# A change to a kernel

A Trainium2 kernel in raw Bass. Each change is traced through the code before it is run; then its result is given, and at the end why.

## The inputs

The reference program's inputs, by name, type and shape:

~~~text
x: float32 [4, 256, 256]
ctx_1024: float32 [4, 256, 128]
L0_xattn_in_proj_w: float32 [256, 128]
L0_xattn_conv_w: float32 [256, 4]
L0_xattn_conv_b: float32 [256]
L0_xattn_x_proj_w: float32 [40, 256]
L0_xattn_dt_proj_w: float32 [256, 8]
L0_xattn_dt_proj_b: float32 [256]
L0_xattn_A_log: float32 [256, 16]
L0_xattn_D: float32 [256]
L0_ffn_w1: float32 [1024, 256]
L0_ffn_g1: float32 [256]
L0_ffn_w2: float32 [1024, 256]
L0_ffn_g2: float32 [256]
L0_ffn_w3: float32 [256, 1024]
L0_ffn_g3: float32 [1024]
~~~

## The kernel

This version passes the check below. Parts that the changes do not touch are left out, as marked.

~~~python
from contextlib import ExitStack
import numpy as np
import concourse.bass as bass
from concourse import mybir
ALU = mybir.AluOpType
ACT = mybir.ActivationFunctionType
AX = mybir.AxisListType.X
F32 = mybir.dt.float32
BF16 = mybir.dt.bfloat16
P = 128
B, L, DM, DI, DS, DC, DR = 4, 256, 128, 256, 16, 4, 8
D, H = 256, 1024
T = B * L
HALF = T // 2
NE = DI // P
NK = L // P
PAIRS = DS // 2
SPLIT = 3
QUAD = 32
DT_ROW = SPLIT * QUAD
XP = DT_ROW + DR
MAGIC = 12582912.0
LN_EPS, RMS_EPS, AMAX_MIN, QMAX = 1e-5, 1e-8, 1e-4, 127.0
C_CONVW, C_CONVB, C_DTB, C_ALOG, C_D, C_END = 0, 8, 10, 12, 44, 46
BANK_B, BANK_Y, BANK_T, BANK_GATE, BANK_UP = 0, 3, 4, 5, 6
BANKS_C = (2, 7)
def build(nc, params, ctx_t, in_w, xproj_w, dt_w, x, w1, w2, w3, g12, g3, out):
    with ExitStack() as stack:
        def sb(name, shape, dt=F32):
            return stack.enter_context(nc.sbuf_tensor(name, shape, dt))
        def sem(name):
            return stack.enter_context(nc.semaphore(name))
        ps = stack.enter_context(nc.psum_tensor("ps", [P, 8, 512], F32))
# ... lines 34 to 40 left out
        wq = sb("wq", [P, 3, 2048], BF16)
        g12b = sb("g12b", [P, 2, D])
        g3b = sb("g3b", [P, H])
        ident = sb("ident", [P, P])
        eye = sb("eye", [DT_ROW, QUAD], BF16)
        sel = sb("sel", [DT_ROW, QUAD, P], BF16)
# ... lines 47 to 66 left out
        hc = sb("hc", [P, 2, 2, NE, L])
        crow = sb("crow", [P, 2, 2, L])
        zhalf = sb("zhalf", [P, 8, L])
        zst = sb("zst", [P, 8, 6])
        zmv = sb("zmv", [P, 8, 2])
        zr = sb("zr", [P, 8])
        zb = sb("zb", [P, 8])
        wsum = sb("wsum", [P, 3])
        ws = sb("ws", [P, 8, 3])
        yd = sb("yd", [P, NE, L])
        x1 = sb("x1", [P, NK, D])
        st = sb("st", [P, NK, 6])
        mv = sb("mv", [P, NK, 2])
        vs = sb("vs", [P, NK])
        rr = sb("rr", [P, NK])
        amax = sb("amax", [P, NK, 2])
        am = sb("am", [P, NK, 2])
# ... lines 84 to 101 left out
        so = sb("so", [P, NK])
        hqt = sb("hqt", [P, 8, P], BF16)
        ob = sb("ob", [P, NK, D])
        sz = pos[:].rearrange("p e (c l) -> p (e c) l", l=L)
        tq = xc[:, 0, :].rearrange("p (k g d) -> p k g d", k=NK, g=2)
        hb = tmp
        hg = lo
# ... lines 109 to 122 left out
        def _(sp):
            sp.dma_start(prm[:], params).then_inc(s["ld_params"], 16)
            sp.dma_start(inw[:], in_w).then_inc(s["ld_ctx"], 16)
            sp.dma_start(ctx_sb[:], ctx_t).then_inc(s["ld_ctx"], 16)
            sp.dma_start(xin[:], x.rearrange("b (k p) d -> p b k d", p=P)).then_inc(s["ld_x"], 16)
            sp.dma_start(xpw[:], xproj_w.rearrange("(e p) r -> p e r", p=P)).then_inc(s["ld_proj"], 16)
            sp.dma_start(dtw[DT_ROW:XP, :], dt_w).then_inc(s["ld_proj"], 16)
            for n, w in enumerate((w1, w2, w3)):
                sp.dma_start(wraw[:, n, :].rearrange("p (k o) -> p k o", o=w.shape[1]),
                             w.rearrange("(k p) o -> p k o", p=P)).then_inc(s["ld_w"], 16)
            sp.dma_start(g12b[:], g12.partition_broadcast(P)).then_inc(s["ld_g"], 16)
            sp.dma_start(g3b[:], g3.partition_broadcast(P)).then_inc(s["ld_g"], 16)
            for b in range(B):
                for k in range(NK):
                    sp.wait_ge(s["out_done"], NK * b + k + 1)
                    sp.dma_start(out[b, k * P:(k + 1) * P, :], ob[:, k, :]).then_inc(stored[k], 16)
            for k in range(NK):
                sp.wait_ge(stored[k], 16 * B)
        @block.tensor
        def _(pe):
# ... lines 143 to 161 left out
            pe.wait_ge(s["consts"], 3)
            pe.matmul(ps[:, 6, 0:3], ones[:], wsum[:], start=True, stop=True).then_inc(s["wtotal_done"], 1)
            def spread_b(g):
                b, j = divmod(g, PAIRS)
                if g >= 2:
                    pe.wait_ge(s["bmul_done"], g - 1)
                for n in range(2):
                    last = pe.matmul(ps[:, BANK_B + g % 2, n * L:(n + 1) * L], sel[:, 2 * j + n, :],
                                     parts[:, b * L:(b + 1) * L], start=True, stop=True)
                last.then_inc(s["bcast_b"], 1)
            def spread_c(g):
                b, j = divmod(g, PAIRS)
                if g >= 2:
                    pe.wait_ge(s["crow_done"], g - 1)
                for n in range(2):
                    last = pe.matmul(ps[:, BANKS_C[g % 2], n * L:(n + 1) * L], sel[:, DS + 2 * j + n, :],
                                     parts[:, b * L:(b + 1) * L], start=True, stop=True)
                last.then_inc(s["bcast_c"], 1)
            def sum_states(g):
                b, j = divmod(g, PAIRS)
                pe.wait_ge(s["hc_done"], g + 1)
                if j == 0 and b:
                    pe.wait_ge(s["gate_add"], b)
                for n in range(2):
                    last = pe.matmul(ps[:, BANK_Y, :], ident[:], hc[:, g % 2, n].rearrange("p e l -> p (e l)"),
                                     start=j == 0 and n == 0, stop=j == PAIRS - 1 and n == 1)
                last.then_inc(s["y_done"], 1)
            def gate_up(b, k, hh):
                m = 2 * (NK * b + k) + hh
                pe.wait_ge(s["xq_done"], NK * b + k + 1)
                if m:
                    pe.wait_ge(s["hid_done"], m)
                if k == 0 and hh == 0:
                    pe.wait_ge(s["xq_done"], NK * (b + 1))
                for g, bank in ((0, BANK_GATE), (1, BANK_UP)):
                    for kt in range(2):
                        last = pe.matmul(ps[:, bank, :], xq[:, k, 2 * g + kt, :],
                                         wq[:, g, kt * H + hh * 512:kt * H + hh * 512 + 512],
                                         start=kt == 0, stop=kt == 1)
                last.then_inc(s["ab_done"], 1)
            def down(b, k):
                i = NK * b + k
                pe.wait_ge(s["hq_done"], i + 1)
                pe.wait_ge(s["hid_done"], 2 * NK * (b + 1))
                if i:
                    pe.wait_ge(s["hqt_done"], 2 * i)
                for r in range(2):
                    for c in range(4):
                        at = (4 * r + c) * P
                        last = pe.transpose(ps[:, BANK_GATE + r, c * P:(c + 1) * P], hg[:, k, at:at + P], ident[:])
                    last.then_inc(s["hqt_ps"], 1)
                pe.wait_ge(s["hqt_done"], 2 * i + 2)
                if k:
                    pe.wait_ge(s["out_done"], i)
                for c in range(8):
                    last = pe.matmul(ps[:, BANK_T, 0:D], hqt[:, c, :], wq[:, 2, c * D:(c + 1) * D],
                                     start=c == 0, stop=c == 7)
                last.then_inc(s["o_done"], 1)
            def ffn(b, slot):
                if slot == 0:
                    pe.wait_ge(s["gate_done"], b + 1)
                    if b:
                        pe.wait_ge(s["out_done"], NK * b)
                    for k in range(NK):
                        for e in range(NE):
                            last = pe.transpose(ps[:, BANK_T, k * D + e * P:k * D + (e + 1) * P],
                                                yd[:, e, k * P:(k + 1) * P], ident[:])
                    last.then_inc(s["yt_done"], 1)
                if slot == 2:
                    for k, bank in ((0, BANK_T), (1, BANK_GATE)):
                        pe.wait_ge(s["tq_done"], NK * b + k + 1)
                        if k == 0:
                            pe.wait_ge(s["x1_done"], b + 1)
                        elif b:
                            pe.wait_ge(s["hqt_done"], 2 * NK * b)
                        for c in range(4):
                            last = pe.transpose(ps[:, bank, c * P:(c + 1) * P],
                                                tq[:, k, c // 2, (c % 2) * P:(c % 2) * P + P], ident[:])
                        last.then_inc(s["tqt_done"], 1)
                if slot == 3:
                    if b == 0:
                        pe.wait_ge(s["wq_done"], 3)
                    gate_up(b, 0, 0)
                if slot == 4:
                    gate_up(b, 0, 1)
                    gate_up(b, 1, 0)
                if slot == 5:
                    gate_up(b, 1, 1)
                if slot == 6:
                    down(b, 0)
                if slot == 7:
                    down(b, 1)
            pe.wait_ge(s["sel_ready"], 1)
            pe.wait_ge(s["split_done"], 2)
            pe.wait_ge(s["relu_done"], 4)
            for g in range(2):
                spread_b(g)
                spread_c(g)
            spread_b(2)
            for g in range(B * PAIRS):
                b, j = divmod(g, PAIRS)
                if g + 3 < B * PAIRS:
                    spread_b(g + 3)
                if g + 2 < B * PAIRS:
                    spread_c(g + 2)
                sum_states(g)
                if b:
                    ffn(b - 1, j)
            for j in range(PAIRS):
                ffn(B - 1, j)
        @block.scalar
        def _(act):
            act.wait_ge(s["ld_params"], 16)
            act.activation(aneg[:].rearrange("p e n -> p (e n)"), prm[:, C_ALOG:C_D], ACT.Exp
                           ).then_inc(s["alog_exp"], 1)
            for h in range(2):
                for e in range(NE):
                    act.wait_ge(s["proj_done"], 2 * h + e + 1)
                    act.activation(xc[:, e, h * HALF:(h + 1) * HALF], ps[:, 2 * h + e, :], ACT.Identity,
                                   bias=prm[:, C_CONVB + e:C_CONVB + e + 1],
                                   scale=prm[:, C_CONVW + 4 * e + 3:C_CONVW + 4 * e + 4]).then_inc(s["conv_init"], 1)
# ... lines 283 to 325 left out
                                              ACT.Exp, scale=aneg[:, e, 2 * j + n:2 * j + n + 1])
                last.then_inc(s["decay_done"], 1)
            def copy_c(g):
                act.wait_ge(s["bcast_c"], g + 1)
                if g >= 2:
                    act.wait_ge(s["hc_done"], g - 1)
                act.activation(crow[:, g % 2].rearrange("p n l -> p (n l)"), ps[:, BANKS_C[g % 2], :], ACT.Copy
                               ).then_inc(s["crow_done"], 1)
            def gate_tanh(b, k, hh):
                m = 2 * (NK * b + k) + hh
                act.wait_ge(s["ab_done"], m + 1)
                if k == 0 and hh == 0:
                    act.wait_ge(s["c1_done"], b + 1)
                if m >= 2:
                    act.wait_ge(s["pm_done"], m - 1)
                act.activation(gt[:, m % 2, :], ps[:, BANK_GATE, :], ACT.Tanh, scale=c1[:, k:k + 1]
                               ).then_inc(s["gtanh_done"], 1)
            def square(b, k):
                i = NK * b + k
                act.wait_ge(s["hid_done"], 2 * (i + 1))
                if i:
                    act.wait_ge(s["ssq_done"], i)
                if b:
                    act.wait_ge(s["ms_done"], i - 1)
                act.activation(hsq[:], hb[:, k, :], ACT.Square, scale=float(H) ** -0.5,
                               accum_out=ssq[:, k:k + 1]).then_inc(s["ssq_done"], 1)
            def copy_hq(b, k):
                i = NK * b + k
                for r in range(2):
                    act.wait_ge(s["hqt_ps"], 2 * i + r + 1)
                    if i:
                        act.wait_ge(s["o_done"], i)
                    act.activation(hqt[:, 4 * r:4 * r + 4, :].rearrange("p c t -> p (c t)"), ps[:, BANK_GATE + r, :],
                                   ACT.Identity, bias=negm[:, 0:1]).then_inc(s["hqt_done"], 1)
            def ffn(b, slot):
                if slot == 4:
                    for k, bank in ((0, BANK_T), (1, BANK_GATE)):
                        act.wait_ge(s["tqt_done"], NK * b + k + 1)
                        if b:
                            act.wait_ge(s["ab_done"], 4 * b)
                        act.activation(xq[:, k].rearrange("p c t -> p (c t)"), ps[:, bank, :], ACT.Identity,
                                       bias=negm[:, 0:1]).then_inc(s["xq_done"], 1)
                    gate_tanh(b, 0, 0)
                if slot == 5:
                    gate_tanh(b, 0, 1)
                    gate_tanh(b, 1, 0)
                if slot == 6:
                    gate_tanh(b, 1, 1)
                    square(b, 0)
                if slot == 7:
                    square(b, 1)
                    copy_hq(b, 0)
                if slot == 8:
                    copy_hq(b, 1)
            for g in range(B * PAIRS):
                b, j = divmod(g, PAIRS)
                decays(g)
                if g:
                    copy_c(g - 1)
# ... lines 385 to 394 left out
                                       scale=ws[:, 1, j - 1:j]).then_inc(s["wtanh_done"], 1)
                if b >= 2:
                    ffn(b - 2, j + PAIRS)
                if b:
                    ffn(b - 1, j)
            copy_c(B * PAIRS - 1)
            ffn(B - 2, PAIRS)
            for j in range(PAIRS + 1):
                ffn(B - 1, j)
        @block.gpsimd
        def _(pool):
            pool.memset(ident[:], 0.0).then_inc(s["eye_ready"], 1)
            pool.memset(eye[:], 0.0).then_inc(s["eye_ready"], 1)
            pool.memset(ones[:], 1.0).then_inc(s["consts"], 1)
            pool.memset(decay[:, :, :, :, 0:1], 0.0).then_inc(s["consts"], 1)
            pool.wait_ge(s["eye_ready"], 2)
            pool.affine_select(out=ident[:], in_=ident[:], compare_op=ALU.not_equal, fill=1.0, base=0,
                               pattern=[[-1, P]], channel_multiplier=1).then_inc(s["consts"], 1)
            for q in range(SPLIT):
# ... lines 414 to 421 left out
            pool.memset(rhalf[:], -0.5).then_inc(s["zscale_step"], 1)
            pool.tensor_scalar(zr[:], zmv[:, :, 1], LN_EPS, None, ALU.add).then_inc(s["zscale_step"], 1)
            pool.wait_ge(s["zscale_step"], 2)
            pool.tensor_tensor(zb[:], zr[:], rhalf[:], ALU.pow).then_inc(s["zscale_step"], 1)
# ... lines 426 to 432 left out
            for i in range(8):
                pool.tensor_scalar(zhalf[:, i, :], xin[:].rearrange("p b k d -> p (b k) d")[:, i, :],
                                   zr[:, i:i + 1], zb[:, i:i + 1], ALU.mult, ALU.add
                                   ).then_inc(s["zhalf_done"], 1)
            def times_c(g):
                pool.wait_ge(s["scan_done"], g + 1)
                pool.wait_ge(s["crow_done"], g + 1)
                if g >= 2:
                    pool.wait_ge(s["y_done"], g - 1)
                pool.tensor_tensor(hc[:, g % 2], state[:, g % 2],
                                   crow[:, g % 2].unsqueeze(2).broadcast_to([P, 2, NE, L]), ALU.mult
                                   ).then_inc(s["hc_done"], 1)
            def hidden_g(b, k):
                i = NK * b + k
                pool.wait_ge(s["hid_done"], 2 * (i + 1))
                if b:
                    pool.wait_ge(s["hqt_ps"], 2 * (i - 1))
                pool.tensor_tensor(hg[:, k, :], hb[:, k, :], g3b[:], ALU.mult).then_inc(s["hg_done"], 1)
            def hidden_rms(b, k):
                i = NK * b + k
                kk = slice(k, k + 1)
                pool.wait_ge(s["ssq_done"], i + 1)
                pool.wait_ge(s["cc_done"], b + 1)
                pool.tensor_scalar(ms[:, kk], ssq[:, kk], ccsq[:, kk], RMS_EPS, ALU.mult, ALU.add
                                   ).then_inc(s["ms_done"], 1)
                pool.wait_ge(s["ms_done"], i + 1)
                pool.tensor_tensor(r3[:, kk], ms[:, kk], rhalf[:, 0:1], ALU.pow).then_inc(s["r3_done"], 1)
                pool.wait_ge(s["r3_done"], i + 1)
                pool.tensor_tensor(rr3[:, kk], r3[:, kk], cc[:, kk], ALU.mult).then_inc(s["rr3_done"], 1)
            def ffn(b, slot):
                if slot == 1:
                    pool.wait_ge(s["mv_done"], b + 1)
                    pool.tensor_scalar(vs[:], mv[:, :, 1], 1.0 + RMS_EPS, LN_EPS * RMS_EPS, ALU.mult, ALU.add
                                       ).then_inc(s["vs_done"], 1)
                    pool.wait_ge(s["vs_done"], b + 1)
                    pool.tensor_tensor(rr[:], vs[:], rhalf[:, 0:NK], ALU.pow).then_inc(s["rr_done"], 1)
                if slot == 2:
                    pool.wait_ge(s["c1_done"], b + 1)
                    if b == 0:
                        pool.wait_ge(s["wat_done"], 1)
                    pool.tensor_scalar(c2[:], am[:, :, 1], ws[:, 7, 1:2], None, ALU.mult).then_inc(s["cc_step"], 1)
                    pool.wait_ge(s["cc_step"], 2 * b + 1)
                    pool.tensor_tensor(cc[:], c1[:], c2[:], ALU.mult).then_inc(s["cc_step"], 1)
                    pool.wait_ge(s["cc_step"], 2 * b + 2)
                    pool.tensor_tensor(ccsq[:], cc[:], cc[:], ALU.mult).then_inc(s["cc_done"], 1)
                if slot == 5:
                    hidden_g(b, 0)
                    hidden_rms(b, 0)
                if slot == 6:
                    hidden_g(b, 1)
                    hidden_rms(b, 1)
            for g in range(B * PAIRS):
                b, j = divmod(g, PAIRS)
                times_c(g)
                if b:
                    ffn(b - 1, j)
            for j in range(PAIRS):
                ffn(B - 1, j)
        @block.vector
        def _(dve):
            dve.wait_ge(s["ld_x"], 16)
            rows = xin[:].rearrange("p b k d -> p (b k) d")
            for i in range(8):
                dve.bn_stats(zst[:, i, :], rows[:, i, :]).then_inc(s["zst_done"], 1)
            for i in range(8):
                dve.wait_ge(s["zst_done"], i + 1)
                dve.bn_aggr(zmv[:, i, :], zst[:, i, :]).then_inc(s["zmv_done"], 1)
            for i in range(4):
# ... lines 501 to 504 left out
                for back in range(1, DC):
# ... lines 506 to 508 left out
                    dve.scalar_tensor_tensor(out=acc[:, :, back:L], in0=src[:, :, 0:L - back],
                                             scalar=prm[:, w:w + 1], in1=acc[:, :, back:L], op0=ALU.mult,
                                             op1=ALU.add).then_inc(s["conv_tap"], 1)
            for i in range(4):
                h, e = divmod(i, 2)
                half = slice(h * HALF, (h + 1) * HALF)
                dve.wait_ge(s["u_tanh"], i + 1)
                dve.scalar_tensor_tensor(out=u2[:, e, half], in0=tmp[:, e, half], scalar=1.0,
                                         in1=xc[:, e, half], op0=ALU.add, op1=ALU.mult).then_inc(s["u_done"], 1)
            dve.wait_ge(s["alog_exp"], 1)
            dve.tensor_scalar(aneg[:], aneg[:], -1.0, None, ALU.mult).then_inc(s["aneg_done"], 1)
# ... lines 520 to 535 left out
            for i in range(4):
                h, e = divmod(i, 2)
                half = slice(h * HALF, (h + 1) * HALF)
                dve.wait_ge(s["softplus_exp"], i + 1)
                dve.tensor_scalar(lo[:, e, half], ex[:, e, half], 1.0, None, ALU.add).then_inc(s["lo_step"], 1)
                dve.wait_ge(s["lo_step"], i + 1)
                dve.scalar_tensor_tensor(out=lo[:, e, half], in0=lo[:, e, half], scalar=-1.0,
                                         in1=ex[:, e, half], op0=ALU.add, op1=ALU.subtract
                                         ).then_inc(s["lo_done"], 1)
            dve.wait_ge(s["wtotal_done"], 1)
            dve.tensor_scalar(ws[:, 0, :], ps[:, 6, 0:3], 1.0 / (H * D), None, ALU.mult).then_inc(s["ws_step"], 1)
            dve.wait_ge(s["ws_step"], 1)
            dve.tensor_scalar(ws[:, 5, :], ws[:, 0, :], RMS_EPS, None, ALU.add).then_inc(s["ws_step"], 1)
            dve.tensor_scalar(ws[:, 2, :], ws[:, 0, :], -1.0, 1.0, ALU.mult, ALU.add).then_inc(s["ws_step"], 1)
            dve.wait_ge(s["ws_step"], 3)
            dve.reciprocal(ws[:, 1, :], ws[:, 5, :]).then_inc(s["winv_done"], 1)
# ... lines 552 to 555 left out
            dve.wait_ge(s["ws_step"], 5)
            dve.tensor_scalar(ws[:, 3, :], ws[:, 2, :], 1.0, None, ALU.add).then_inc(s["wln_in"], 1)
            dve.wait_ge(s["wln_in"], 1)
            dve.scalar_tensor_tensor(out=ws[:, 5, :], in0=ws[:, 3, :], scalar=-1.0, in1=ws[:, 2, :],
                                     op0=ALU.add, op1=ALU.subtract).then_inc(s["ws_step"], 1)
            dve.reciprocal(ws[:, 6, :], ws[:, 3, :]).then_inc(s["ws_step"], 1)
            dve.wait_ge(s["ws_step"], 7)
# ... lines 563 to 583 left out
            def times_b(g):
                b, j = divmod(g, PAIRS)
                if j == 0 and b in (0, 2):
                    dve.wait_ge(s["du_done"], b // 2 + 1)
                dve.wait_ge(s["bcast_b"], g + 1)
                if g >= 2:
                    dve.wait_ge(s["scan_done"], g - 1)
                row = ps[:, BANK_B + g % 2, :].rearrange("p (n l) -> p n l", l=L)
                dve.tensor_tensor(bu[:, g % 2], row.unsqueeze(2).broadcast_to([P, 2, NE, L]),
                                  du[:, :, b * L:(b + 1) * L].unsqueeze(1).broadcast_to([P, 2, NE, L]),
                                  ALU.mult).then_inc(s["bmul_done"], 1)
            def scan(g):
                dve.wait_ge(s["decay_done"], g + 1)
                dve.wait_ge(s["bmul_done"], g + 1)
                if g >= 2:
                    dve.wait_ge(s["hc_done"], g - 1)
                dve.tensor_tensor_scan(state[:, g % 2].rearrange("p n e l -> p (n e l)"),
                                       decay[:, g % 2].rearrange("p n e l -> p (n e l)"),
                                       bu[:, g % 2].rearrange("p n e l -> p (n e l)"), 0.0,
                                       ALU.mult, ALU.add).then_inc(s["scan_done"], 1)
            def hidden(b, k, hh):
                m = 2 * (NK * b + k) + hh
                dve.wait_ge(s["gtanh_done"], m + 1)
                if m:
                    dve.wait_ge(s["hid_done"], m)
                dve.scalar_tensor_tensor(out=pm[:], in0=gt[:, m % 2, :], scalar=1.0, in1=ps[:, BANK_GATE, :],
                                         op0=ALU.add, op1=ALU.mult).then_inc(s["pm_done"], 1)
                dve.wait_ge(s["pm_done"], m + 1)
                if b and hh == 0:
                    dve.wait_ge(s["ssq_done"], NK * b + k - 1)
                    dve.wait_ge(s["hg_done"], NK * b + k - 1)
                dve.tensor_tensor(hb[:, k, hh * 512:(hh + 1) * 512], pm[:], ps[:, BANK_UP, :], ALU.mult
                                  ).then_inc(s["hid_done"], 1)
            def hidden_max(b, k):
                i = NK * b + k
                dve.wait_ge(s["hg_done"], i + 1)
                dve.tensor_reduce(amax3[:, k:k + 1], hg[:, k, :], AX, ALU.max, apply_absolute_value=True
                                  ).then_inc(s["amax3_done"], 1)
            def hidden_quant(b, k):
                i = NK * b + k
                kk = slice(k, k + 1)
                dve.wait_ge(s["rr3_done"], i + 1)
                dve.wait_ge(s["amax3_done"], i + 1)
                dve.tensor_scalar(am3[:, kk], amax3[:, kk], rr3[:, kk], AMAX_MIN, ALU.mult, ALU.max
                                  ).then_inc(s["am3_done"], 1)
                dve.wait_ge(s["am3_done"], i + 1)
                dve.reciprocal(rcp3[:, kk], am3[:, kk]).then_inc(s["rcp3_done"], 1)
                dve.tensor_tensor(so[:, kk], am3[:, kk], ws[:, 7, 2:3], ALU.mult)
                dve.wait_ge(s["rcp3_done"], i + 1)
                dve.tensor_scalar(f3[:, kk], rcp3[:, kk], rr3[:, kk], QMAX, ALU.mult, ALU.mult
                                  ).then_inc(s["f3_done"], 1)
                dve.wait_ge(s["f3_done"], i + 1)
                dve.tensor_scalar(hg[:, k, :], hg[:, k, :], f3[:, kk], MAGIC, ALU.mult, ALU.add
                                  ).then_inc(s["hq_done"], 1)
            def result(b, k):
                i = NK * b + k
                dve.wait_ge(s["o_done"], i + 1)
                if b:
                    dve.wait_ge(stored[k], 16 * b)
                dve.scalar_tensor_tensor(out=ob[:, k, :], in0=ps[:, BANK_T, 0:D], scalar=so[:, k:k + 1],
                                         in1=x1[:, k, :], op0=ALU.mult, op1=ALU.add).then_inc(s["out_done"], 1)
            def ffn(b, slot):
                if slot == 1:
                    dve.wait_ge(s["y_done"], PAIRS * (b + 1))
                    if b:
                        dve.wait_ge(s["yt_done"], b)
                    for e in range(NE):
                        last = dve.scalar_tensor_tensor(
                            out=yd[:, e, :], in0=u2[:, e, b * L:(b + 1) * L], scalar=dhalf[:, e:e + 1],
                            in1=ps[:, BANK_Y, e * L:(e + 1) * L], op0=ALU.mult, op1=ALU.add)
                    last.then_inc(s["gate_add"], 1)
                    dve.wait_ge(s["gate_add"], b + 1)
                    dve.wait_ge(s["sz_done"], 2 * (b + 1))
                    dve.tensor_tensor(yd[:], yd[:], sz[:, 2 * b:2 * b + 2, :], ALU.mult).then_inc(s["gate_done"], 1)
                if slot == 2:
                    dve.wait_ge(s["yt_done"], b + 1)
                    dve.tensor_tensor(x1[:].rearrange("p k d -> p (k d)"), ps[:, BANK_T, :],
                                      xin[:, b].rearrange("p k d -> p (k d)"), ALU.add).then_inc(s["x1_done"], 1)
                    dve.wait_ge(s["x1_done"], b + 1)
                    for k in range(NK):
                        last = dve.bn_stats(st[:, k, :], x1[:, k, :])
                    last.then_inc(s["st_done"], 1)
                    dve.wait_ge(s["st_done"], b + 1)
                    for k in range(NK):
                        last = dve.bn_aggr(mv[:, k, :], st[:, k, :])
                    last.then_inc(s["mv_done"], 1)
                    dve.wait_ge(s["mv_done"], b + 1)
                    if b == 0:
                        dve.wait_ge(s["ld_g"], 32)
                    for k in range(NK):
                        for g in range(2):
                            last = dve.scalar_tensor_tensor(out=tq[:, k, g, :], in0=x1[:, k, :],
                                                            scalar=mv[:, k, 0:1], in1=g12b[:, g, :],
                                                            op0=ALU.subtract, op1=ALU.mult)
                    last.then_inc(s["centred"], 1)
                    dve.wait_ge(s["centred"], b + 1)
                    dve.tensor_reduce(amax[:], tq[:], AX, ALU.max, apply_absolute_value=True
                                      ).then_inc(s["amax_done"], 1)
                if slot == 3:
                    dve.wait_ge(s["rr_done"], b + 1)
                    dve.wait_ge(s["amax_done"], b + 1)
                    for k in range(NK):
                        last = dve.tensor_scalar(am[:, k, :], amax[:, k, :], rr[:, k:k + 1], AMAX_MIN,
                                                 ALU.mult, ALU.max)
                    last.then_inc(s["am_done"], 1)
# ... lines 689 to 696 left out
                    dve.wait_ge(s["fq_done"], b + 1)
                    for k in range(NK):
                        for g in range(2):
                            last = dve.tensor_scalar(tq[:, k, g, :], tq[:, k, g, :], fq[:, k, g:g + 1], MAGIC,
                                                     ALU.mult, ALU.add)
                        last.then_inc(s["tq_done"], 1)
                if slot == 4:
                    hidden(b, 0, 0)
                if slot == 5:
                    hidden(b, 0, 1)
                    hidden(b, 1, 0)
                if slot == 6:
                    hidden(b, 1, 1)
                    hidden_max(b, 0)
                if slot == 7:
                    hidden_quant(b, 0)
                    hidden_max(b, 1)
                if slot == 8:
                    hidden_quant(b, 1)
                    result(b, 0)
                if slot == 9:
                    result(b, 1)
            times_b(0)
            for g in range(B * PAIRS):
                b, j = divmod(g, PAIRS)
                if g + 1 < B * PAIRS:
                    times_b(g + 1)
                scan(g)
                if 1 <= g <= 8:
# ... lines 726 to 728 left out
                    dve.scalar_tensor_tensor(out=sz[:, i, :], in0=sz[:, i, :], scalar=1.0, in1=zhalf[:, i, :],
                                             op0=ALU.add, op1=ALU.mult).then_inc(s["sz_done"], 1)
                if b == 0:
                    if 3 <= j <= 5:
                        dve.wait_ge(s["wtanh_done"], j - 2)
                        dve.tensor_scalar(wq[:, j - 3, :], wraw[:, j - 3, :], MAGIC, MAGIC, ALU.add,
                                          ALU.subtract).then_inc(s["wq_done"], 1)
                if b >= 2:
                    ffn(b - 2, j + PAIRS)
                if b:
                    ffn(b - 1, j)
            ffn(B - 2, PAIRS)
            ffn(B - 2, PAIRS + 1)
            for j in range(PAIRS + 2):
                ffn(B - 1, j)
def kernel(x, ctx_1024, L0_xattn_in_proj_w, L0_xattn_conv_w, L0_xattn_conv_b, L0_xattn_x_proj_w,
           L0_xattn_dt_proj_w, L0_xattn_dt_proj_b, L0_xattn_A_log, L0_xattn_D, L0_ffn_w1, L0_ffn_g1,
           L0_ffn_w2, L0_ffn_g2, L0_ffn_w3, L0_ffn_g3):
    import concourse.bacc as bacc
    from concourse.bass_utils import run_bass_kernel_spmd
    def halves(a):
        a = np.asarray(a).reshape(NE, P, -1)
        return a.transpose(1, 0, 2).reshape(P, -1)
    xw = np.asarray(L0_xattn_x_proj_w).T
    arrays = {
        "params": np.concatenate([halves(L0_xattn_conv_w), halves(L0_xattn_conv_b), halves(L0_xattn_dt_proj_b),
                                  halves(L0_xattn_A_log), halves(L0_xattn_D)], axis=1),
        "ctx_t": np.asarray(ctx_1024).reshape(T, DM).T,
        "in_w": np.asarray(L0_xattn_in_proj_w).T,
        "xproj_w": np.concatenate([xw[:, DR:]] * SPLIT + [xw[:, :DR]], axis=1),
        "dt_w": np.asarray(L0_xattn_dt_proj_w).T,
        "x": np.asarray(x),
        "w1": np.asarray(L0_ffn_w1).T,
        "w2": np.asarray(L0_ffn_w2).T,
        "w3": np.asarray(L0_ffn_w3).T,
        "g12": np.stack([np.asarray(L0_ffn_g1), np.asarray(L0_ffn_g2)]),
        "g3": np.asarray(L0_ffn_g3),
    }
    arrays = {n: np.ascontiguousarray(a) for n, a in arrays.items()}
    nc = bacc.Bacc("TRN2", target_bir_lowering=False, num_devices=1)
    args = [nc.dram_tensor(n, a.shape, F32, kind="ExternalInput").ap() for n, a in arrays.items()]
    out = nc.dram_tensor("out", (B, L, D), F32, kind="ExternalOutput").ap()
    build(nc, *args, out)
    got = run_bass_kernel_spmd(nc, [arrays], core_ids=[0])
    return got.results[0]["out"]
~~~

## The check

Each version is built for the chip and then run in the instruction-level simulator with its race detector on. The run must end, and the outputs must be finite and agree with the reference within bounds. A version can fail by a data race, a semaphore race, a deadlock, NaN or inf, wrong values, a read of memory that it has not written, or a refusal by the build. The simulator fills memory that was never written with NaN and refuses most reads of bytes that still belong to an earlier tile.

## Change 1, to the kernel above

~~~diff
--- before.py
+++ after.py
@@ -22,8 +22,8 @@
 MAGIC = 12582912.0
 LN_EPS, RMS_EPS, AMAX_MIN, QMAX = 1e-5, 1e-8, 1e-4, 127.0
 C_CONVW, C_CONVB, C_DTB, C_ALOG, C_D, C_END = 0, 8, 10, 12, 44, 46
-BANK_B, BANK_Y, BANK_T, BANK_GATE, BANK_UP = 0, 3, 4, 5, 6
-BANKS_C = (2, 7)
+SLOTS = 13
+BANK_B, BANK_C, BANK_Y, BANK_T, BANK_GATE, BANK_UP, BANK_OUT = 0, 2, 3, 4, 5, 6, 7
 def build(nc, params, ctx_t, in_w, xproj_w, dt_w, x, w1, w2, w3, g12, g3, out):
     with ExitStack() as stack:
         def sb(name, shape, dt=F32):
@@ -74,7 +74,7 @@
         wsum = sb("wsum", [P, 3])
         ws = sb("ws", [P, 8, 3])
         yd = sb("yd", [P, NE, L])
-        x1 = sb("x1", [P, NK, D])
+        x1 = sb("x1", [P, 2, NK, D])
         st = sb("st", [P, NK, 6])
         mv = sb("mv", [P, NK, 2])
         vs = sb("vs", [P, NK])
@@ -171,10 +171,10 @@
                 last.then_inc(s["bcast_b"], 1)
             def spread_c(g):
                 b, j = divmod(g, PAIRS)
-                if g >= 2:
-                    pe.wait_ge(s["crow_done"], g - 1)
+                if g:
+                    pe.wait_ge(s["crow_done"], g)
                 for n in range(2):
-                    last = pe.matmul(ps[:, BANKS_C[g % 2], n * L:(n + 1) * L], sel[:, DS + 2 * j + n, :],
+                    last = pe.matmul(ps[:, BANK_C, n * L:(n + 1) * L], sel[:, DS + 2 * j + n, :],
                                      parts[:, b * L:(b + 1) * L], start=True, stop=True)
                 last.then_inc(s["bcast_c"], 1)
             def sum_states(g):
@@ -199,7 +199,7 @@
                                          wq[:, g, kt * H + hh * 512:kt * H + hh * 512 + 512],
                                          start=kt == 0, stop=kt == 1)
                 last.then_inc(s["ab_done"], 1)
-            def down(b, k):
+            def turn_hidden(b, k):
                 i = NK * b + k
                 pe.wait_ge(s["hq_done"], i + 1)
                 pe.wait_ge(s["hid_done"], 2 * NK * (b + 1))
@@ -208,20 +208,23 @@
                 for r in range(2):
                     for c in range(4):
                         at = (4 * r + c) * P
-                        last = pe.transpose(ps[:, BANK_GATE + r, c * P:(c + 1) * P], hg[:, k, at:at + P], ident[:])
+                        last = pe.transpose(ps[:, BANK_GATE + r, c * P:(c + 1) * P], hg[:, k, at:at + P],
+                                            ident[:])
                     last.then_inc(s["hqt_ps"], 1)
+            def down(b, k):
+                i = NK * b + k
                 pe.wait_ge(s["hqt_done"], 2 * i + 2)
-                if k:
+                if i:
                     pe.wait_ge(s["out_done"], i)
                 for c in range(8):
-                    last = pe.matmul(ps[:, BANK_T, 0:D], hqt[:, c, :], wq[:, 2, c * D:(c + 1) * D],
-                                     start=c == 0, stop=c == 7)
+                    last = pe.matmul(ps[:, BANK_OUT, 0:D], hqt[:, c, :],
+                                     wq[:, 2, c * D:(c + 1) * D], start=c == 0, stop=c == 7)
                 last.then_inc(s["o_done"], 1)
             def ffn(b, slot):
                 if slot == 0:
                     pe.wait_ge(s["gate_done"], b + 1)
                     if b:
-                        pe.wait_ge(s["out_done"], NK * b)
+                        pe.wait_ge(s["xq_done"], NK * b)
                     for k in range(NK):
                         for e in range(NE):
                             last = pe.transpose(ps[:, BANK_T, k * D + e * P:k * D + (e + 1) * P],
@@ -238,37 +241,40 @@
                             last = pe.transpose(ps[:, bank, c * P:(c + 1) * P],
                                                 tq[:, k, c // 2, (c % 2) * P:(c % 2) * P + P], ident[:])
                         last.then_inc(s["tqt_done"], 1)
-                if slot == 3:
-                    if b == 0:
-                        pe.wait_ge(s["wq_done"], 3)
-                    gate_up(b, 0, 0)
-                if slot == 4:
-                    gate_up(b, 0, 1)
-                    gate_up(b, 1, 0)
-                if slot == 5:
-                    gate_up(b, 1, 1)
-                if slot == 6:
+                if slot == 3 and b == 0:
+                    pe.wait_ge(s["wq_done"], 3)
+                if 3 <= slot <= 6:
+                    gate_up(b, (slot - 3) // 2, (slot - 3) % 2)
+                if slot == 7:
+                    turn_hidden(b, 0)
+                if slot == 8:
                     down(b, 0)
-                if slot == 7:
+                if slot == 9:
+                    turn_hidden(b, 1)
+                if slot == 10:
                     down(b, 1)
             pe.wait_ge(s["sel_ready"], 1)
             pe.wait_ge(s["split_done"], 2)
             pe.wait_ge(s["relu_done"], 4)
-            for g in range(2):
+            for g in range(3):
                 spread_b(g)
-                spread_c(g)
-            spread_b(2)
+                if g == 0:
+                    spread_c(g)
             for g in range(B * PAIRS):
                 b, j = divmod(g, PAIRS)
                 if g + 3 < B * PAIRS:
                     spread_b(g + 3)
-                if g + 2 < B * PAIRS:
-                    spread_c(g + 2)
+                if g + 1 < B * PAIRS:
+                    spread_c(g + 1)
                 sum_states(g)
+                if b >= 2:
+                    ffn(b - 2, j + PAIRS)
                 if b:
                     ffn(b - 1, j)
-            for j in range(PAIRS):
-                ffn(B - 1, j)
+            for slot in range(SLOTS):
+                if slot + PAIRS < SLOTS:
+                    ffn(B - 2, slot + PAIRS)
+                ffn(B - 1, slot)
         @block.scalar
         def _(act):
             act.wait_ge(s["ld_params"], 16)
@@ -329,7 +335,7 @@
                 act.wait_ge(s["bcast_c"], g + 1)
                 if g >= 2:
                     act.wait_ge(s["hc_done"], g - 1)
-                act.activation(crow[:, g % 2].rearrange("p n l -> p (n l)"), ps[:, BANKS_C[g % 2], :], ACT.Copy
+                act.activation(crow[:, g % 2].rearrange("p n l -> p (n l)"), ps[:, BANK_C, :], ACT.Copy
                                ).then_inc(s["crow_done"], 1)
             def gate_tanh(b, k, hh):
                 m = 2 * (NK * b + k) + hh
@@ -358,24 +364,21 @@
                     act.activation(hqt[:, 4 * r:4 * r + 4, :].rearrange("p c t -> p (c t)"), ps[:, BANK_GATE + r, :],
                                    ACT.Identity, bias=negm[:, 0:1]).then_inc(s["hqt_done"], 1)
             def ffn(b, slot):
-                if slot == 4:
+                if slot == 5:
                     for k, bank in ((0, BANK_T), (1, BANK_GATE)):
                         act.wait_ge(s["tqt_done"], NK * b + k + 1)
                         if b:
                             act.wait_ge(s["ab_done"], 4 * b)
                         act.activation(xq[:, k].rearrange("p c t -> p (c t)"), ps[:, bank, :], ACT.Identity,
                                        bias=negm[:, 0:1]).then_inc(s["xq_done"], 1)
-                    gate_tanh(b, 0, 0)
-                if slot == 5:
-                    gate_tanh(b, 0, 1)
-                    gate_tanh(b, 1, 0)
-                if slot == 6:
-                    gate_tanh(b, 1, 1)
+                if 6 <= slot <= 9:
+                    gate_tanh(b, (slot - 6) // 2, (slot - 6) % 2)
+                if slot == 8:
                     square(b, 0)
-                if slot == 7:
+                if slot == 10:
                     square(b, 1)
                     copy_hq(b, 0)
-                if slot == 8:
+                if slot == 12:
                     copy_hq(b, 1)
             for g in range(B * PAIRS):
                 b, j = divmod(g, PAIRS)
@@ -398,9 +401,10 @@
                 if b:
                     ffn(b - 1, j)
             copy_c(B * PAIRS - 1)
-            ffn(B - 2, PAIRS)
-            for j in range(PAIRS + 1):
-                ffn(B - 1, j)
+            for slot in range(SLOTS):
+                if slot + PAIRS < SLOTS:
+                    ffn(B - 2, slot + PAIRS)
+                ffn(B - 1, slot)
         @block.gpsimd
         def _(pool):
             pool.memset(ident[:], 0.0).then_inc(s["eye_ready"], 1)
@@ -442,12 +446,14 @@
                 pool.tensor_tensor(hc[:, g % 2], state[:, g % 2],
                                    crow[:, g % 2].unsqueeze(2).broadcast_to([P, 2, NE, L]), ALU.mult
                                    ).then_inc(s["hc_done"], 1)
-            def hidden_g(b, k):
-                i = NK * b + k
-                pool.wait_ge(s["hid_done"], 2 * (i + 1))
+            def hidden_g(b, k, hh):
+                i = NK * b + k
+                part = slice(hh * 512, (hh + 1) * 512)
+                pool.wait_ge(s["hid_done"], 2 * i + hh + 1)
                 if b:
                     pool.wait_ge(s["hqt_ps"], 2 * (i - 1))
-                pool.tensor_tensor(hg[:, k, :], hb[:, k, :], g3b[:], ALU.mult).then_inc(s["hg_done"], 1)
+                pool.tensor_tensor(hg[:, k, part], hb[:, k, part], g3b[:, part], ALU.mult
+                                   ).then_inc(s["hg_done"], 1)
             def hidden_rms(b, k):
                 i = NK * b + k
                 kk = slice(k, k + 1)
@@ -460,13 +466,13 @@
                 pool.wait_ge(s["r3_done"], i + 1)
                 pool.tensor_tensor(rr3[:, kk], r3[:, kk], cc[:, kk], ALU.mult).then_inc(s["rr3_done"], 1)
             def ffn(b, slot):
-                if slot == 1:
+                if slot == 2:
                     pool.wait_ge(s["mv_done"], b + 1)
                     pool.tensor_scalar(vs[:], mv[:, :, 1], 1.0 + RMS_EPS, LN_EPS * RMS_EPS, ALU.mult, ALU.add
                                        ).then_inc(s["vs_done"], 1)
                     pool.wait_ge(s["vs_done"], b + 1)
                     pool.tensor_tensor(rr[:], vs[:], rhalf[:, 0:NK], ALU.pow).then_inc(s["rr_done"], 1)
-                if slot == 2:
+                if slot == 3:
                     pool.wait_ge(s["c1_done"], b + 1)
                     if b == 0:
                         pool.wait_ge(s["wat_done"], 1)
@@ -475,19 +481,23 @@
                     pool.tensor_tensor(cc[:], c1[:], c2[:], ALU.mult).then_inc(s["cc_step"], 1)
                     pool.wait_ge(s["cc_step"], 2 * b + 2)
                     pool.tensor_tensor(ccsq[:], cc[:], cc[:], ALU.mult).then_inc(s["cc_done"], 1)
-                if slot == 5:
-                    hidden_g(b, 0)
+                if 5 <= slot <= 8:
+                    hidden_g(b, (slot - 5) // 2, (slot - 5) % 2)
+                if slot == 7:
                     hidden_rms(b, 0)
-                if slot == 6:
-                    hidden_g(b, 1)
+                if slot == 9:
                     hidden_rms(b, 1)
             for g in range(B * PAIRS):
                 b, j = divmod(g, PAIRS)
                 times_c(g)
+                if b >= 2:
+                    ffn(b - 2, j + PAIRS)
                 if b:
                     ffn(b - 1, j)
-            for j in range(PAIRS):
-                ffn(B - 1, j)
+            for slot in range(SLOTS):
+                if slot + PAIRS < SLOTS:
+                    ffn(B - 2, slot + PAIRS)
+                ffn(B - 1, slot)
         @block.vector
         def _(dve):
             dve.wait_ge(s["ld_x"], 16)
@@ -611,12 +621,12 @@
                 dve.wait_ge(s["pm_done"], m + 1)
                 if b and hh == 0:
                     dve.wait_ge(s["ssq_done"], NK * b + k - 1)
-                    dve.wait_ge(s["hg_done"], NK * b + k - 1)
+                    dve.wait_ge(s["hg_done"], 2 * (NK * b + k - 1))
                 dve.tensor_tensor(hb[:, k, hh * 512:(hh + 1) * 512], pm[:], ps[:, BANK_UP, :], ALU.mult
                                   ).then_inc(s["hid_done"], 1)
             def hidden_max(b, k):
                 i = NK * b + k
-                dve.wait_ge(s["hg_done"], i + 1)
+                dve.wait_ge(s["hg_done"], 2 * (i + 1))
                 dve.tensor_reduce(amax3[:, k:k + 1], hg[:, k, :], AX, ALU.max, apply_absolute_value=True
                                   ).then_inc(s["amax3_done"], 1)
             def hidden_quant(b, k):
@@ -640,8 +650,8 @@
                 dve.wait_ge(s["o_done"], i + 1)
                 if b:
                     dve.wait_ge(stored[k], 16 * b)
-                dve.scalar_tensor_tensor(out=ob[:, k, :], in0=ps[:, BANK_T, 0:D], scalar=so[:, k:k + 1],
-                                         in1=x1[:, k, :], op0=ALU.mult, op1=ALU.add).then_inc(s["out_done"], 1)
+                dve.scalar_tensor_tensor(out=ob[:, k, :], in0=ps[:, BANK_OUT, 0:D],
+                                         scalar=so[:, k:k + 1], in1=x1[:, b % 2, k, :], op0=ALU.mult, op1=ALU.add).then_inc(s["out_done"], 1)
             def ffn(b, slot):
                 if slot == 1:
                     dve.wait_ge(s["y_done"], PAIRS * (b + 1))
@@ -657,11 +667,11 @@
                     dve.tensor_tensor(yd[:], yd[:], sz[:, 2 * b:2 * b + 2, :], ALU.mult).then_inc(s["gate_done"], 1)
                 if slot == 2:
                     dve.wait_ge(s["yt_done"], b + 1)
-                    dve.tensor_tensor(x1[:].rearrange("p k d -> p (k d)"), ps[:, BANK_T, :],
+                    dve.tensor_tensor(x1[:, b % 2].rearrange("p k d -> p (k d)"), ps[:, BANK_T, :],
                                       xin[:, b].rearrange("p k d -> p (k d)"), ALU.add).then_inc(s["x1_done"], 1)
                     dve.wait_ge(s["x1_done"], b + 1)
                     for k in range(NK):
-                        last = dve.bn_stats(st[:, k, :], x1[:, k, :])
+                        last = dve.bn_stats(st[:, k, :], x1[:, b % 2, k, :])
                     last.then_inc(s["st_done"], 1)
                     dve.wait_ge(s["st_done"], b + 1)
                     for k in range(NK):
@@ -672,14 +682,14 @@
                         dve.wait_ge(s["ld_g"], 32)
                     for k in range(NK):
                         for g in range(2):
-                            last = dve.scalar_tensor_tensor(out=tq[:, k, g, :], in0=x1[:, k, :],
+                            last = dve.scalar_tensor_tensor(out=tq[:, k, g, :], in0=x1[:, b % 2, k, :],
                                                             scalar=mv[:, k, 0:1], in1=g12b[:, g, :],
                                                             op0=ALU.subtract, op1=ALU.mult)
                     last.then_inc(s["centred"], 1)
+                if slot == 3:
                     dve.wait_ge(s["centred"], b + 1)
                     dve.tensor_reduce(amax[:], tq[:], AX, ALU.max, apply_absolute_value=True
                                       ).then_inc(s["amax_done"], 1)
-                if slot == 3:
                     dve.wait_ge(s["rr_done"], b + 1)
                     dve.wait_ge(s["amax_done"], b + 1)
                     for k in range(NK):
@@ -700,21 +710,18 @@
                             last = dve.tensor_scalar(tq[:, k, g, :], tq[:, k, g, :], fq[:, k, g:g + 1], MAGIC,
                                                      ALU.mult, ALU.add)
                         last.then_inc(s["tq_done"], 1)
-                if slot == 4:
-                    hidden(b, 0, 0)
-                if slot == 5:
-                    hidden(b, 0, 1)
-                    hidden(b, 1, 0)
-                if slot == 6:
-                    hidden(b, 1, 1)
+                if 5 <= slot <= 8:
+                    hidden(b, (slot - 5) // 2, (slot - 5) % 2)
+                if slot == 7:
                     hidden_max(b, 0)
-                if slot == 7:
+                if slot == 8:
                     hidden_quant(b, 0)
+                if slot == 9:
                     hidden_max(b, 1)
-                if slot == 8:
+                if slot == 10:
                     hidden_quant(b, 1)
                     result(b, 0)
-                if slot == 9:
+                if slot == 12:
                     result(b, 1)
             times_b(0)
             for g in range(B * PAIRS):
@@ -737,10 +744,10 @@
                     ffn(b - 2, j + PAIRS)
                 if b:
                     ffn(b - 1, j)
-            ffn(B - 2, PAIRS)
-            ffn(B - 2, PAIRS + 1)
-            for j in range(PAIRS + 2):
-                ffn(B - 1, j)
+            for slot in range(SLOTS):
+                if slot + PAIRS < SLOTS:
+                    ffn(B - 2, slot + PAIRS)
+                ffn(B - 1, slot)
 def kernel(x, ctx_1024, L0_xattn_in_proj_w, L0_xattn_conv_w, L0_xattn_conv_b, L0_xattn_x_proj_w,
            L0_xattn_dt_proj_w, L0_xattn_dt_proj_b, L0_xattn_A_log, L0_xattn_D, L0_ffn_w1, L0_ffn_g1,
            L0_ffn_w2, L0_ffn_g2, L0_ffn_w3, L0_ffn_g3):
~~~

### Trace

**1. Diff in order.**
- Constants: SLOTS=13; one C bank (2), BANK_OUT=7 for the down product.
- x1 gains a batch-parity axis (+2 KiB per partition).
- spread_c and copy_c use bank 2, and the wait becomes `crow_done >= g`.
- PE `down` splits into turn_hidden (slots 7, 9) and down (slots 8, 10). The product goes to bank 7 and waits `out_done >= i` for every i>0.
- PE slot 0 waits `xq_done >= NK*b`; gate_up is at slots 3..6.
- The PE prologue and loop issue spread_c one group ahead.
- ACT: xq slot 5, tanh 6..9, squares 8 and 10, copies 10 and 12.
- Pool: rr slot 2, cc slot 3, hidden_g halved at 5..8, rms 7 and 9.
- DVE: amax moves to slot 3, hidden 5..8, max 7 and 9, quant 8 and 10, results 10 and 12.
- All four engines get an overlapped tail.

**2. Are all slots reached?** In the loop, batch f runs slots 0..7 beside groups 8(f+1).., then 8..15 through `ffn(b - 2, j + PAIRS)`. The tail runs ffn(2, 8..12) and ffn(3, 0..12). The last used slot is 12 (copy_hq, result). Every call occurs once, with older batch first on each engine, so counters rise in order.

**3. Bank 2 with one buffer.** Prologue: b0, c0, b1, b2. Round 0 issues c1 after `crow_done >= 1`, which copy_c(0) gives. Round 15 issues c16 after count 16, so copy_c(15) has read the bank. The last is c31 in round 30, count 31. The read waits `bcast_c >= g+1`. The next overwrite always follows the read.

**4. Can the main stream lock?** PE round r needs copy_c(r), in ACT round r+1, for both spread_c(r+1) and sum_states(r). So ACT's FFN work in round r must not need PE's FFN work in round r. ACT 5 needs PE 2; ACT 6..9 need PE 3..6; ACT 10 needs PE 7; ACT 12 needs PE 9 and 8. All are at least one round older.

**5. PE blocked two rounds behind ACT.** Slot 3 waits for xq at ACT slot 5. For ACT to reach round r+2 it needs spread_c(r+1), which PE issued at the head of round r. copy_c(r+1) waits `hc_done >= r`, hence times_c(r-1), already available. DVE needs scan(r+1), whose hc wait is also r, and times_b(r+2), covered by spread_b(r+3). gate_up number m at slot 3+m waits hidden m-1 at DVE 4+m and tanh at ACT 5+m: again r+1 and r+2. Slot 7 waits DVE 8 and ACT 9; slot 8 waits ACT 10; slot 10 waits ACT 12. None reaches r+3. The prefetch distance of one is just enough.

**6. Batch seam, f=0, rounds 16 to 20.** PE round 16 sum_states waits gate_add 1... for b=2 it waits 2, from DVE round 17, slot 1 of batch 1. DVE must pass hidden(0,1,1) in round 16: tanh is ACT round 17, whose copy_c(16) uses spread_c(16) from PE round 15. hidden_quant(0,0) needs Pool slot 7, fed by square at ACT 8. hidden_max(0,1) needs Pool slot 8, round 16; its times_c(16) needs copy_c(16) and `y_done >= 15`, from sum_states(14). No edge returns to the blocked sum.
PE 17 turn_hidden(0,1) waits quant in DVE 18, which needs rms in Pool 17 and square(0,1) in ACT 18. ACT 18 needs spread_c(17), from PE 16's head. DVE 18 then wants result(0,0), from down(0,0) in PE 16, which waited copy_hq(0,0) in ACT 18. PE 18 down(0,1) waits `out_done >= 1` and copy_hq in ACT 20; spread_c(19) was issued at PE 18's head. Then tq transposes wait DVE 19, fed by Pool 18's rr. The chain drains.

**7. PSUM users.** Bank 4 for batch b: yt transposes wait `xq_done >= 2b`, so ACT read the old tq; tq transposes wait x1_done, so DVE read yt. Removing the out_done wait is matched by the product's move to bank 7. There, down(i) waits `out_done >= i`, including k=0, where each older result was read. Bank 5: turn_hidden waits hid_done 4(b+1), which follows tanh and both hidden reads, and hqt_done 2i. The next tq k=1 waits hqt_done 4b. Bank 6's next gate_up is later on PE than that wait. Each bank start uses its own group's start flag, with no second group open there.

**8. x1 parity.** x1 of batch 1 is written in DVE round 18, while result(0,1) reads plane 0 in round 20. Batch 2 rewrites plane 0 in round 26; PE down(1,0) in round 24 waits `out_done >= 2` before yt of batch 2, and DVE waits that yt. All four uses carry `b % 2`; out_done's operands are one PSUM tensor, one SBUF tensor and an SBUF scalar, legal for DVE.

**9. Halved hidden_g.** hid_done 2i+hh+1 names exactly the written half. hg_done now counts 2 per i: max waits 2(i+1); overwriting hb waits 2(i-1), that is, item i-2 complete. For i=2: 2, both halves of item 0. ssq_done i-1 covers the square. hg overwrite waits hqt_ps 2(i-1), both transposes of i-2. All operands are SBUF, legal for Pool, with shapes 512.

**10. Small tensors across the seam.** Does c1 of batch f+1 (DVE slot 3, round +11) overtake tanh at ACT slot 9? hidden(f,1,1) waited gtanh_done, so no. cc is rewritten by Pool after c1_done, which DVE reaches only after rr3_done in quant(f,1). rr: DVE's am waits rr_done, and mv is rewritten later. ssq[k] is rewritten after ms_done i-1. hqt waits o_done i. ob waits stored[k]. The separated amax keeps its `centred` wait. For tq, the batch-f reads precede gate_up, and DVE has waited its tanh before rewriting.

**11. Left-out lines.** The waits of decays, the DVE lines producing fq and c1, and part of the ACT loop are not printed. The space total cannot be formed, and growth is 2 KiB.

**12. Weighing.** No fault followed from a step. The riskiest new access is spread_c into the single bank 2, closed by `pe.wait_ge(s["crow_done"], g)`; the riskiest schedule is PE waiting on ACT two rounds ahead, opened by spread_c(g+1) standing before ffn. The forecast is a pass, with deadlock as the remaining risk.

Verdict before the run: it passes the check (chance of passing: 86 in 100).

### Result

The version passed the check.

## Why change 1 passed

A near version failed with a data race:

~~~text
PsumBankConflict: PSUM bank conflict (core 0): PE WRITE(ps) and the earlier DVE READ(ps) both use PSUM bank 7, partitions 0-31, and nothing orders them: the earlier instruction is DVE instruction #168 and engine PE is only synchronized with DVE instructions through #167.
[cut]
~~~

From that version to this one:

~~~diff
--- before.py
+++ after.py
@@ -215,8 +215,8 @@
                 i = NK * b + k
                 pe.wait_ge(s["hqt_done"], 2 * i + 2)
-                if b:
-                    pe.wait_ge(s["out_done"], i - 1)
+                if i:
+                    pe.wait_ge(s["out_done"], i)
                 for c in range(8):
-                    last = pe.matmul(ps[:, BANK_OUT, k * D:(k + 1) * D], hqt[:, c, :],
+                    last = pe.matmul(ps[:, BANK_OUT, 0:D], hqt[:, c, :],
                                      wq[:, 2, c * D:(c + 1) * D], start=c == 0, stop=c == 7)
                 last.then_inc(s["o_done"], 1)
@@ -651,5 +651,5 @@
                 if b:
                     dve.wait_ge(stored[k], 16 * b)
-                dve.scalar_tensor_tensor(out=ob[:, k, :], in0=ps[:, BANK_OUT, k * D:(k + 1) * D],
+                dve.scalar_tensor_tensor(out=ob[:, k, :], in0=ps[:, BANK_OUT, 0:D],
                                          scalar=so[:, k:k + 1], in1=x1[:, b % 2, k, :], op0=ALU.mult, op1=ALU.add).then_inc(s["out_done"], 1)
             def ffn(b, slot):
~~~

The most fragile place is the down product's new home, bank 7. `down(b, k)` writes `ps[:, BANK_OUT, 0:D]` for every item, and `result` reads the same bank on DVE. The line that keeps them apart is `pe.wait_ge(s["out_done"], i)` under `if i:`. Item i is written only after the results of items 0 to i-1 have been read.

The near version put the two items of a batch in separate column halves, `k * D:(k + 1) * D`, and waited `out_done >= i - 1` only `if b:`. The halves share no bytes but do share a bank. In batch 0, `down(0, 1)` had no `out_done` wait at all.

The message names a PE write after DVE read #168 in bank 7, with PE synchronized only through #167. The likely pair is `down(0, 1)` and `result(0, 0)`. In DVE slot 10, `result(b, 0)` directly follows the `hq_done` instruction of `hidden_quant(b, 1)`, the last DVE work that `turn_hidden(b, 1)` makes PE wait for.

The deciding rule is in the message and in the Trainium skill's PSUM page: two engines on one bank and quadrant must be ordered, even at disjoint columns.

On a chip. No chip run of this version is shown, and a pass in the simulator leaves that open.

The trace in hindsight. The forecast was right. Step 7 decided it: "down(i) waits `out_done >= i`, including k=0", exactly what the near version lacked, though the step spoke of read results and not of the bank rule for disjoint columns. Recounted: c16 waits count 16, from `copy_c(15)`; PE slot 8 in round 16 waits ACT round 18, opened by `spread_c(17)` at that PE round's head; plane 0 of x1 is rewritten in round 26, after `out_done >= 2` in PE round 24. Step 10 leaves out xq, whose rewrite `ab_done >= 4 * b` guards. Steps 4 to 6 rested partly on the left-out waits of `decays` and the ACT loop; the run settles the deadlock doubt in the simulator.

To carry over. When successive matmul results move to a PSUM bank that another engine reads, check that each write waits for every earlier read of that bank, first batch included; separate columns do not replace that wait.
